# A change to a kernel

A Trainium2 kernel in Tile for eight cores. Each change is traced through the code before it is run; then its result is given, and at the end why.

## The inputs

From the reference program:

~~~python
kernel_name = 'mk_seq_postln_d2_jaxref_r4_33772b'
~~~

The reference program's inputs, by name, type and shape, before any split over the cores:

~~~text
L0_attn_x: bfloat16 [4, 1024, 256]
L0_attn_W_in: bfloat16 [1024, 256]
L0_attn_conv_w: bfloat16 [512, 1, 4]
L0_attn_conv_b: bfloat16 [512]
L0_attn_W_x: bfloat16 [96, 512]
L0_attn_W_dt: bfloat16 [512, 64]
L0_attn_b_dt: bfloat16 [512]
L0_attn_A_log: bfloat16 [512, 16]
L0_attn_W_out: bfloat16 [256, 512]
L0_ffn_w1: bfloat16 [1024, 256]
L0_ffn_b1: bfloat16 [1024]
L0_ffn_w2: bfloat16 [256, 1024]
L0_ffn_b2: bfloat16 [256]
L1_attn_Wq: bfloat16 [256, 256]
L1_attn_Wk: bfloat16 [256, 256]
L1_attn_Wv: bfloat16 [256, 256]
L1_attn_Wo: bfloat16 [256, 256]
L1_attn_bo: bfloat16 [256]
L1_ffn_router_W: bfloat16 [256, 15]
L1_ffn_router_b: bfloat16 [15]
L1_ffn_sW1: bfloat16 [256, 256]
L1_ffn_sb1: bfloat16 [256]
L1_ffn_sW2: bfloat16 [256, 256]
L1_ffn_sb2: bfloat16 [256]
L1_ffn_eW1: bfloat16 [15, 256, 256]
L1_ffn_eb1: bfloat16 [15, 256]
L1_ffn_eW2: bfloat16 [15, 256, 256]
L1_ffn_eb2: bfloat16 [15, 256]
~~~

## The kernel

This version passes the check below.

~~~python
import numpy as np
import ml_dtypes
import concourse.bass as bass
import concourse.tile as tile
from concourse import mybir
from concourse.libnrt import PhysicalAddress, get_dma_mask_from_physical, logical_to_physical_core_id
f32 = mybir.dt.float32
bf = mybir.dt.bfloat16
A = mybir.ActivationFunctionType
ALU = mybir.AluOpType
AX = mybir.AxisListType
f16 = mybir.dt.float16
NEG = -1.0e30
EPS = 1e-5
DVE_C = ()
SAFE = 75.0
FILL = 1900
FILL_T = 1400
TW = 2560
def input_shard_spec():
    return {
        "L0_attn_x": (("core_a", "core_b"), None, None),
        "L0_attn_W_dt": ("hbm", None),
        "L0_attn_b_dt": ("hbm",),
        "L0_attn_A_log": ("hbm", None),
    }
def _tables():
    a = np.arange(128)[:, None]
    b = np.arange(128)[None, :]
    t = np.zeros((2, 128, 20, 128), np.float32)
    for p in range(2):
        tri = np.where(a <= b, 0.0, NEG)
        band = np.where((a <= b) & (a >= b - 64), 0.0, NEG)
        prev = np.where(a >= b + 64, 0.0, NEG)
        for v in range(2):
            t[p, :, v] = tri
            t[p, :, 2 + v] = 0.0 if p == 1 else NEG
            t[p, :, 4 + v] = band
            t[p, :, 6 + v] = prev
            t[p, :, 8 + v] = band
            t[p, :, 10 + v] = prev if p == 1 else NEG
        t[p, :, 12] = tri.T
        t[p, :, 13] = band.T
        t[p, :, 14] = 0.0 if p == 1 else NEG
        t[p, :, 15] = prev.T
        t[p, :, 16] = prev.T if p == 1 else NEG
        t[p, :, 17] = 1.0
        h = np.arange(128) // 16
        t[p, :, 18, 0] = np.where(h % 2 == 0, 0.25, 0.0)
        t[p, :, 18, 1] = np.where(h % 2 == 1, 0.25, 0.0)
        for i in range(8):
            t[p, :, 18, 8 + i] = h == i
    oh = np.zeros((128, 16, 128), np.float32)
    for e in range(16):
        oh[e, e, :] = 1.0
    bft = ml_dtypes.bfloat16
    return np.eye(128, dtype=np.float32).astype(bft), t.astype(bft), oh.astype(bft)
def kernel(tc, ins, outs):
    nc = tc.nc
    idn, tabs, onehot = _tables()
    id_d = nc.inline_tensor(idn, "idn")
    tab_d = nc.inline_tensor(tabs, "tabs")
    oh_d = nc.inline_tensor(onehot, "onehot")
    out = outs[0]
    x_in = ins["L0_attn_x"]
    bc_d = nc.dram_tensor("bc_scratch", [32, 1024], f16)
    from contextlib import ExitStack
    with ExitStack() as st:
        st.enter_context(nc.allow_low_precision("16-bit operands, fp32 accumulation"))
        cst = st.enter_context(tc.sbuf_pool(name="cst", bufs=1))
        wk = st.enter_context(tc.sbuf_pool(name="wk", bufs=2))
        nat = st.enter_context(tc.sbuf_pool(name="nat", bufs=1))
        pp = st.enter_context(tc.psum_pool(name="pp", bufs=1))
        mam = st.enter_context(tc.sbuf_pool(name="mam", bufs=1))
        fst = ExitStack()
        fr = fst.enter_context(tc.sbuf_pool(name="fr", bufs=1))
        PB = {"mm": 3, "yacc": 1, "acc": 2, "S": 2}
        def ptile(tag, shape=(128, 512), dt=f32):
            return pp.tile(list(shape), dt, name=tag, tag=tag, bufs=PB[tag])
        def act_copy(o, i):
            nc.scalar.activation(o, i, A.Copy)
        def dve_copy(o, i):
            nc.vector.tensor_copy(o, i)
        ET = mybir.EngineType
        cols = [0.0]
        def mm_(o_, lhsT, rhs, **kw):
            n_ = 1
            for d_ in rhs.shape[1:]:
                n_ *= d_
            cols[0] += n_ * rhs.shape[0] / 128.0
            nc.tensor.matmul(o_, lhsT=lhsT, rhs=rhs, **kw)
        zt = cst.tile([128, 512], bf, name="zt")
        nc.vector.memset(zt[:], 0.0)
        def filler(o_, n, start):
            for i in range(n):
                mm_(o_, lhsT=zt[:, 0:128], rhs=zt[:], start=start, stop=start)
        def fill_to(o_, target, start=False):
            while cols[0] < target:
                filler(o_, 1, start)
            cols[0] = 0.0
        st.enter_context(tc.manual_schedule(engines={ET.PE, ET.Activation, ET.DVE, ET.Pool, ET.SP}))
        identt = cst.tile([128, 128], bf, name="identt")
        ident = identt[:]
        identh = cst.tile([128, 128], f16, name="identh")
        win = fr.tile([128, 6, 256], bf, name="win")
        W_in = ins["L0_attn_W_in"]
        xn = fr.tile([128, 8, 256], bf, name="xn")
        cw = cst.tile([128, 4, 4], bf, name="cw")
        cb = cst.tile([128, 4], bf, name="cb")
        wx = fr.tile([96, 512], bf, name="wx")
        alog = cst.tile([128, 2, 16], bf, name="alog")
        wdt = fr.tile([128, 2, 64], bf, name="wdt")
        bdt = cst.tile([128, 2], bf, name="bdt")
        wout = nat.tile([128, 2, 512], bf, name="wout")
        xown = cst.tile([128, 4, 256], bf, name="xown")
        tab = cst.tile([128, 20, 128], bf, name="tab")
        w1n = nat.tile([128, 8, 256], bf, name="w1n")
        w2n = nat.tile([128, 2, 1024], bf, name="w2n")
        qkvo_n = nat.tile([128, 4, 2, 256], bf, name="qkvo_n")
        rows = cst.tile([128, 1024 + 256 * 4 + 16], bf, name="rows")
        eb1 = cst.tile([128, 256], bf, name="eb1")
        rw = cst.tile([128, 2, 15], bf, name="rw")
        oh = cst.tile([128, 16, 128], bf, name="oh")
        eb2 = cst.tile([128, 256], bf, name="eb2")
        ew = {}
        def x_load(eng, a, n):
            eng.dma_start(out=xn[:, a:a + n, :], in_=x_in[0, a * 128:(a + n) * 128, :].rearrange("(b p) h -> p b h", p=128))
        nc.scalar.dma_start(out=ident, in_=id_d[:, :])
        nc.sync.dma_start(out=win[:, 0:4, :], in_=W_in[0:512, :].rearrange("(t p) h -> p t h", p=128))
        x_load(nc.scalar, 0, 2)
        nc.sync.dma_start(out=cw[:], in_=ins["L0_attn_conv_w"].rearrange("(t p) o k -> p t (o k)", p=128))
        nc.scalar.dma_start(out=cb[:], in_=ins["L0_attn_conv_b"].rearrange("(t p) -> p t", p=128))
        nc.sync.dma_start(out=wx[:], in_=ins["L0_attn_W_x"][:, :])
        nc.scalar.dma_start(out=alog[:], in_=ins["L0_attn_A_log"].rearrange("(t p) n -> p t n", p=128))
        nc.sync.dma_start(out=wdt[:], in_=ins["L0_attn_W_dt"].rearrange("(t p) r -> p t r", p=128))
        nc.scalar.dma_start(out=bdt[:], in_=ins["L0_attn_b_dt"].rearrange("(t p) -> p t", p=128))
        x_load(nc.sync, 2, 6)
        nc.sync.dma_start(out=w1n[:], in_=ins["L0_ffn_w1"].rearrange("(t p) d -> p t d", p=128))
        nc.sync.dma_start(out=w2n[:], in_=ins["L0_ffn_w2"].rearrange("(t p) d -> p t d", p=128))
        par_s = nc.sync.partition_id() % 2
        par_v = nc.vector.partition_id() % 2
        nc.sync.dma_start(out=win[:, 4:6, :], in_=W_in[bass.ds(par_s * 256 + 512, 256), :].rearrange("(t p) h -> p t h", p=128))
        woi = ins["L0_attn_W_out"].rearrange("(t p) d -> p t d", p=128)
        ro = {}
        def loads_a():
            for s_, off in ((0, par_s * 256), (1, (1 - par_s) * 256)):
                nc.sync.dma_start(out=wout[:, :, s_ * 256:(s_ + 1) * 256], in_=woi[:, :, bass.ds(off, 256)])
            for i, nm in enumerate(("Wq", "Wk", "Wv", "Wo")):
                nc.sync.dma_start(out=qkvo_n[:, i], in_=ins["L1_attn_" + nm].rearrange("(t p) d -> p t d", p=128))
            nc.sync.dma_start(out=xown[:], in_=x_in[0, :, :].rearrange("(j two p) h -> two p j h", p=128, two=2)[bass.ds(par_s, 1), :, :, :].rearrange("o p j h -> p (o j) h"))
            nc.sync.dma_start(out=tab[:], in_=tab_d[bass.ds(par_s, 1), :, :, :].rearrange("o p a b -> p (o a) b"))
            pos = 0
            for nm, src, n in (("b1", ins["L0_ffn_b1"], 1024), ("b2", ins["L0_ffn_b2"], 256), ("bo", ins["L1_attn_bo"], 256),
                               ("sb2", ins["L1_ffn_sb2"], 256), ("rb", ins["L1_ffn_router_b"], 15)):
                nc.sync.dma_start(out=rows[0:1, pos:pos + n], in_=src.rearrange("(o n) -> o n", o=1))
                ro[nm] = rows[:, pos:pos + n]
                pos += n if n != 15 else 16
        def loads_b():
            nc.sync.dma_start(out=rw[:], in_=ins["L1_ffn_router_W"].rearrange("(t p) e -> p t e", p=128))
            nc.sync.dma_start(out=oh[:], in_=oh_d[:, :, :])
            nc.sync.dma_start(out=eb1[0:15, :], in_=ins["L1_ffn_eb1"][:, :])
            nc.sync.dma_start(out=eb1[15:16, :], in_=ins["L1_ffn_sb1"].rearrange("(o n) -> o n", o=1))
            nc.sync.dma_start(out=eb2[0:15, :], in_=ins["L1_ffn_eb2"][:, :])
        def loads_c():
            fst.close()
            late = st.enter_context(tc.sbuf_pool(name="late", bufs=1, reuse_waits="tile"))
            ew[1] = late.tile([128, 16, 2, 256], bf, name="ew1")
            ew[2] = late.tile([128, 16, 2, 256], bf, name="ew2")
            qzs.append(late.tile([128, 4, 2, 2, 128], f16, name="qz1"))
            nc.gpsimd.memset(qzs[1][:], 0.0)
            for dst, a_, b_ in ((ew[1], "eW1", "sW1"), (ew[2], "eW2", "sW2")):
                nc.sync.dma_start(out=dst[:, 0:15].rearrange("p e t h -> p (e t) h"), in_=ins["L1_ffn_" + a_].rearrange("e (t p) h -> p (e t) h", p=128))
                nc.sync.dma_start(out=dst[:, 15], in_=ins["L1_ffn_" + b_].rearrange("(t p) h -> p t h", p=128))
        ones_row = tab[:, 17, :]
        def transpose_to(dst, srcs, width=128, eng=dve_copy, parts=128, tag="mm"):
            dt = srcs[0].dtype
            ps = ptile(tag, (128, len(srcs), 128), dt)
            idt = ident if dt == bf else identh[:]
            for i, s in enumerate(srcs):
                w = s.shape[0]
                nc.tensor.transpose(ps[0:s.shape[1], i, 0:w], s, idt[0:w, 0:w])
            def fin(e=None):
                (e or eng)(dst, ps[0:parts, :, 0:width])
            if eng is None:
                return fin
            fin()
        half = cst.tile([128, 1], f32, name="half")
        xT = fr.tile([128, 2, 8, 128], bf, name="xT")
        winT = fr.tile([128, 2, 6, 128], bf, name="winT")
        wxT = fr.tile([128, 4, 96], bf, name="wxT")
        wdtT = fr.tile([64, 2, 128], bf, name="wdtT")
        cdiag = fr.tile([128, 4, 4, 128], bf, name="cdiag")
        cwf = cst.tile([128, 4, 4], f32, name="cwf")
        cbf = cst.tile([128, 4], f32, name="cbf")
        bdtf = cst.tile([128, 2], f32, name="bdtf")
        Aneg = cst.tile([128, 2, 16], f32, name="Aneg")
        xs = fr.tile([128, 4, 1028], f16, name="xs")
        xc = fr.tile([128, 4, 1024], f16, name="xc")
        res = cst.tile([128, 2, 1024], f16, name="res")
        xd = fr.tile([96, 1024], f16, name="xd")
        delta = cst.tile([128, 2, 1024], f32, name="delta")
        du = cst.tile([128, 2, 1024], f16, name="du")
        xTf = xT[:].rearrange("p k b l -> p k (b l)")
        def xs_mm(t, a, n, eng):
            ps = ptile("mm", (128, n))
            for k in range(2):
                mm_(ps[:], lhsT=winT[:, k, t, :], rhs=xTf[:, k, a:a + n], start=k == 0, stop=k == 1)
            eng(xs[:, t, 3 + a:3 + a + n], ps[:])
        def conv_mm(t, a, n, tag="mm"):
            ps = ptile(tag, (128, n))
            for k in range(4):
                mm_(ps[:], lhsT=cdiag[:, t, k, :], rhs=xs[:, t, a + k:a + k + n], start=k == 0, stop=k == 3)
            nc.scalar.activation(xc[:, t, a:a + n], ps[:], A.Silu, bias=cbf[:, t:t + 1])
        def xdbl_mm(a, n):
            ps = ptile("acc", (128, n))
            for t in range(4):
                mm_(ps[0:96, :], lhsT=wxT[:, t, :], rhs=xc[:, t, a:a + n], start=t == 0, stop=t == 3)
            nc.vector.tensor_copy(xd[:, a:a + n], ps[0:96, :])
            nc.sync.dma_start(out=bc_d[:, a:a + n], in_=xd[64:96, a:a + n])
        def delta_mm(t, a, n):
            ps = ptile("mm", (128, n))
            mm_(ps[:], lhsT=wdtT[:, t, :], rhs=xd[0:64, a:a + n], start=True, stop=True)
            nc.scalar.activation(delta[:, t, a:a + n], ps[:], A.Softplus, bias=bdtf[:, t:t + 1])
        def du_mul(t, a, n):
            nc.vector.tensor_tensor(du[:, t, a:a + n], delta[:, t, a:a + n], xc[:, bass.ds(par_v * 2 + t, 1), a:a + n].rearrange("p o l -> p (o l)"), ALU.mult)
        def res_mm(t, a, n):
            ps = ptile("mm", (128, n))
            for k in range(2):
                mm_(ps[:], lhsT=winT[:, k, 4 + t, :], rhs=xTf[:, k, a:a + n], start=k == 0, stop=k == 1)
            nc.scalar.activation(res[:, t, a:a + n], ps[:], A.Silu)
        fp = ptile("yacc")
        filler(fp[:], 9, True)
        nc.gpsimd.memset(half[:], -0.5)
        nc.gpsimd.memset(rows[:], 0.0)
        nc.gpsimd.memset(eb1[:], 0.0)
        nc.gpsimd.memset(eb2[:], 0.0)
        for t in range(4):
            nc.gpsimd.memset(xs[:, t, 0:3], 0.0)
        nc.scalar.activation(Aneg[:], alog[:], A.Exp)
        al = cst.tile([128, 10], f32, name="al")
        w1s = w1n[:].rearrange("p t d -> p (t d)").bitcast(f16).rearrange("p (t d) -> p t d", t=8)
        w2s = w2n[:].rearrange("p t d -> p (t d)").bitcast(f16).rearrange("p (t d) -> p t d", t=2)
        warm = cst.tile([128, 1], f32, name="warm")
        nc.scalar.activation(warm[:], half[:], A.Silu)
        nc.gpsimd.tensor_copy(cwf[:], cw[:])
        nc.gpsimd.tensor_copy(cbf[:], cb[:])
        nc.gpsimd.tensor_copy(bdtf[:], bdt[:])
        nc.gpsimd.tensor_scalar(Aneg[:], Aneg[:], -1.0, None, ALU.mult)
        transpose_to(winT[:, 0, 0:4], [win[:, t, 0:128] for t in range(4)], eng=act_copy)
        transpose_to(winT[:, 1, 0:4], [win[:, t, 128:256] for t in range(4)], eng=act_copy)
        transpose_to(xT[:, :, 0:2, :], [xn[:, b, k * 128:(k + 1) * 128] for k in range(2) for b in range(2)], eng=None)(
            lambda o, i: nc.vector.tensor_copy(o, i.rearrange("p (k b) l -> p k b l", k=2)))
        for t in range(4):
            for k in range(4):
                nc.vector.tensor_scalar(cdiag[:, t, k, :], ident, cwf[:, t, k:k + 1], None, ALU.mult)
            xs_mm(t, 0, 256, act_copy if t % 2 else dve_copy)
        filler(fp[:], 2, True)
        for t in range(4):
            conv_mm(t, 0, 256, tag="mm")
        transpose_to(wxT[:], [wx[:, t * 128:(t + 1) * 128] for t in range(4)], width=96, tag="S")
        transpose_to(wdtT[:], [wdt[:, t, :] for t in range(2)], parts=64, tag="S")
        nc.vector.tensor_copy(identh[:], ident)
        filler(fp[:], 3, True)
        nc.vector.tensor_reduce(al[:, 0:8], w1n[:], AX.X, ALU.add, apply_absolute_value=True)
        nc.vector.tensor_scalar(al[:, 0:8], al[:, 0:8], 1.0 / 256, None, ALU.mult)
        xdbl_mm(0, 256)
        nc.vector.tensor_reduce(al[:, 8:10], w2n[:], AX.X, ALU.add, apply_absolute_value=True)
        nc.vector.tensor_scalar(al[:, 8:10], al[:, 8:10], 1.0 / 1024, None, ALU.mult)
        filler(fp[:], 3, True)
        for t in range(2):
            delta_mm(t, 0, 256)
        filler(fp[:], 5, True)
        for t in range(2):
            du_mul(t, 0, 256)
        KVW = 256 + 272 + 2
        ysend = cst.tile([128, 4, 256], bf, name="ysend")
        yrecv = cst.tile([128, 4, 256], bf, name="yrecv")
        ykeep = cst.tile([128, 4, 256], bf, name="ykeep")
        kvown = cst.tile([128, 4, KVW], f16, name="kvown")
        kvrecv = cst.tile([128, 5, KVW], f16, name="kvrecv")
        osend = cst.tile([128, 4, 256], bf, name="osend")
        okown = cst.tile([128, 2], f32, name="okown")
        okall = cst.tile([128, 8, 2], f32, name="okall")
        oall = nc.dram_tensor("oall", [4, 8, 128, 256], bf)
        oall2 = nc.dram_tensor("oall2", [4, 8, 128, 256], bf)
        nc.gpsimd.memset(kvrecv[:, 0, :], 0.0)
        coll = st.enter_context(tc.collective(replica_groups=[list(range(8))], shared_outs=[yrecv[:], kvrecv[:, 1:5], okall[:], oall[:, :, :, :], oall2[:, :, :, :]], sems=17))
        sems = list(coll.sems)
        def pair_send(dst, src, sem):
            for arm in tc.SwitchCoreId([mybir.EngineType.Pool], n=128):
                r = arm.logical % 8
                phys = logical_to_physical_core_id(arm.logical - r + (r ^ 1), arm.node_id_4, trn_type="TRN2")
                pa = PhysicalAddress.from_phys(phys)
                coll.remote_dma(dst, src, remote_sem=sem, dma_engine_mask=get_dma_mask_from_physical(arm.pa.phys, phys), pid=pa.pnc, routing_id=pa.rid)
            coll.wait_inc(sem, 16, acquire=[dst], expected_ns=2500)
        hst = cst.tile([128, 2, 16], f32, name="hst")
        free = dict(PB)
        def acq(tag):
            while free[tag] == 0:
                yield
            free[tag] -= 1
        def rel(tag):
            free[tag] += 1
        def ln_a(src):
            stt = wk.tile([128, 6], f32, name="ln_st", tag="ln_st", bufs=4)
            mv = wk.tile([128, 2], f32, name="ln_mv", tag="ln_mv", bufs=4)
            rs = wk.tile([128, 1], f32, name="ln_rs", tag="ln_rs", bufs=4)
            nc.vector.bn_stats(stt[:], src)
            nc.vector.bn_aggr(mv[:], stt[:])
            nc.vector.tensor_scalar(rs[:], mv[:, 1:2], EPS, None, ALU.add)
            nc.gpsimd.tensor_tensor(rs[:], rs[:], half[:], ALU.pow)
            return mv, rs
        def ln_b(dst, src, mr):
            nc.vector.tensor_scalar(dst, src, mr[0][:, 0:1], mr[1][:], ALU.subtract, ALU.mult)
        def to_T(dst, src):
            return transpose_to(dst, [src[:, k * 128:(k + 1) * 128] for k in range(2)], eng=None)
        LC = 256
        NS = 64
        bcg, yacc, dpt, dat, hct = {}, {}, {}, {}, {}
        def mamba_load(c):
            c0 = c * LC
            for g in range(4):
                b_ = mam.tile([128, 4, LC], f16, name="brep", tag="brep", bufs=5)
                c_ = mam.tile([128, 4, LC], f16, name="crep", tag="crep", bufs=5)
                nc.sync.dma_start(out=b_[:], in_=bc_d[4 * g:4 * g + 4, c0:c0 + LC].unsqueeze(0).broadcast_to((128, 4, LC)))
                nc.sync.dma_start(out=c_[:], in_=bc_d[16 + 4 * g:20 + 4 * g, c0:c0 + LC].unsqueeze(0).broadcast_to((128, 4, LC)))
                bcg[c, g] = (b_, c_)
        def m_dbu(p):
            c, pr = divmod(p, 8)
            brep = bcg[c, pr // 2][0]
            dbt = wk.tile([128, 2, 2, LC], f16, name="dbt", tag="dbt", bufs=3)
            n0 = (pr % 2) * 2
            (nc.gpsimd if pr % 4 == 3 else nc.vector).tensor_tensor(
                dbt[:], du[:, :, c * LC:(c + 1) * LC].unsqueeze(1).broadcast_to((128, 2, 2, LC)),
                brep[:, n0:n0 + 2, :].unsqueeze(2).broadcast_to((128, 2, 2, LC)), ALU.mult)
            dpt[p] = dbt
        def m_exp(s):
            c, n = divmod(s, 16)
            da = wk.tile([128, 2, LC], f16, name="da", tag="da", bufs=16)
            for t in range(2):
                nc.scalar.activation(da[:, t], delta[:, t, c * LC:(c + 1) * LC], A.Exp, scale=Aneg[:, t, n:n + 1])
            dat[s] = da
        def m_main(s):
            c, n = divmod(s, 16)
            h = wk.tile([128, 2, LC], bf, name="h", tag="h", bufs=3)
            da, dps = dat.pop(s), dpt[s // 2][:, s % 2]
            for t in range(2):
                init = 0.0 if c == 0 else hst[:, t, n:n + 1]
                nc.vector.tensor_tensor_scan(h[:, t], da[:, t], dps[:, t], init, ALU.mult, ALU.add)
            if c < 3:
                nc.gpsimd.tensor_copy(hst[:, :, n], h[:, :, LC - 1])
            hc = wk.tile([128, 2, LC], bf, name="hc", tag="hc", bufs=4)
            nc.gpsimd.tensor_tensor(hc[:], h[:], bcg[c, n // 4][1][:, n % 4].unsqueeze(1).broadcast_to((128, 2, LC)), ALU.mult)
            hct[s] = hc
        def m_y(s):
            c, n = divmod(s, 16)
            if n == 0:
                yacc[c] = ptile("yacc", (128, 2, LC))
            mm_(yacc[c][:].rearrange("p t l -> p (t l)"), lhsT=ident, rhs=hct.pop(s)[:].rearrange("p t l -> p (t l)"), start=n == 0, stop=n == 15)
        def m_out(c):
            yv = yacc[c][:].rearrange("p t (two l) -> p t two l", two=2)
            rv = res[:, :, c * LC:(c + 1) * LC].rearrange("p t (two l) -> p t two l", two=2)
            for dst, sel in ((ysend, 1 - par_v), (ykeep, par_v)):
                nc.vector.tensor_tensor(dst[:, c, :].rearrange("p (t l) -> p t l", t=2), yv[:, :, bass.ds(sel, 1)].rearrange("p t o l -> p t (o l)"),
                                        rv[:, :, bass.ds(sel, 1)].rearrange("p t o l -> p t (o l)"), ALU.mult)
        woutT = cst.tile([128, 4, 256], bf, name="woutT")
        w1T = cst.tile([128, 2, 8, 128], f16, name="w1T")
        w2T = cst.tile([128, 8, 256], f16, name="w2T")
        qkvoT = cst.tile([128, 4, 2, 256], bf, name="qkvoT")
        qmask = cst.tile([128, 2], f32, name="qmask")
        expctl = {"hold": False}
        def gen_pro():
            transpose_to(xT[:, 0, 2:8, :], [xn[:, b, 0:128] for b in range(2, 8)])
            transpose_to(xT[:, 1, 2:8, :], [xn[:, b, 128:256] for b in range(2, 8)], eng=act_copy)
            yield
            for t in range(4):
                xs_mm(t, 256, 384, act_copy)
            yield
            for t in range(4):
                xs_mm(t, 640, 384, act_copy if t % 2 else dve_copy)
            for k in range(2):
                transpose_to(winT[:, k, 4:6], [win[:, 4 + t, k * 128:(k + 1) * 128] for t in range(2)])
            yield
            for t in range(4):
                conv_mm(t, 256, 384)
            yield
            for t in range(4):
                conv_mm(t, 640, 384)
            yield
            xdbl_mm(256, 384)
            for c in range(2):
                for t in range(2):
                    res_mm(t, c * 512, 512)
            yield
            xdbl_mm(640, 384)
            mamba_load(1)
            for a_ in (256, 640):
                for t in range(2):
                    delta_mm(t, a_, 384)
            yield
            for t in range(2):
                du_mul(t, 256, 384)
            yield
            for t in range(2):
                du_mul(t, 640, 384)
            mark["pro"] = True
        mark = {}
        def gen_weights():
            for i in range(6):
                yield
            while "pro" not in mark:
                yield
            for g in range(2):
                nc.scalar.activation(w1n[:, 4 * g:4 * g + 4], w1n[:, 4 * g:4 * g + 4], A.Sign)
                yield
            for t in range(8):
                nc.vector.tensor_scalar(w1s[:, t], w1n[:, t], al[:, t:t + 1], None, ALU.mult)
            for o in range(2):
                transpose_to(woutT[:, :, o * 128:(o + 1) * 128], [wout[:, o, t * 128:(t + 1) * 128] for t in range(4)], eng=act_copy)
            yield
            for k in range(2):
                for g in range(2):
                    transpose_to(w1T[:, k, 4 * g:4 * g + 4], [w1s[:, 4 * g + t, k * 128:(k + 1) * 128] for t in range(4)], eng=act_copy if g else dve_copy)
                yield
            for g in range(2):
                nc.scalar.activation(w2n[:, g], w2n[:, g], A.Sign)
                yield
            for t in range(2):
                nc.vector.tensor_scalar(w2s[:, t], w2n[:, t], al[:, 8 + t:9 + t], None, ALU.mult)
            mark["w1"] = True
            yield
            for o in range(2):
                for g in range(2):
                    transpose_to(w2T[:, 4 * g:4 * g + 4, o * 128:(o + 1) * 128], [w2s[:, o, (4 * g + t) * 128:(4 * g + t + 1) * 128] for t in range(4)], eng=act_copy if g else dve_copy)
                yield
            nc.vector.tensor_copy(qmask[:], tab[:, 18, 0:2])
            for n_, i in enumerate((1, 2, 0, 3)):
                for f in range(2):
                    transpose_to(qkvoT[:, i, :, f * 128:(f + 1) * 128], [qkvo_n[:, i, f, k * 128:(k + 1) * 128] for k in range(2)], eng=act_copy if f else dve_copy)
                yield
            mark["weights"] = True
        x2b, qm = {}, {}
        cTs = [cst.tile([128, 128], bf, name=f"cT{i}") for i in range(2)]
        qzs = [cst.tile([128, 4, 2, 2, 128], f16, name="qz0")]
        for i in range(2):
            nc.gpsimd.memset(cTs[i][:], 0.0)
        nc.gpsimd.memset(qzs[0][:], 0.0)
        qabs = cst.tile([8, 2, 4], f32, name="qabs")
        nc.gpsimd.memset(kvown[:, :, 528:530], 0.0)
        def gen_front(j):
            while "w1" not in mark:
                yield
            yield from acq("acc")
            o = ptile("acc", (128, 256))
            mm_(o[:], lhsT=ident, rhs=xown[:, j, :], start=True, stop=False)
            for t in range(2):
                mm_(o[:], lhsT=ykeep[:, j, t * 128:(t + 1) * 128], rhs=woutT[:, t, :], start=False, stop=False)
            for t in range(2):
                mm_(o[:], lhsT=yrecv[:, j, t * 128:(t + 1) * 128], rhs=woutT[:, 2 + t, :], start=False, stop=t == 1)
            mr = ln_a(o[:])
            yield
            x1 = wk.tile([128, 256], f16, name="x1", tag="x1")
            ln_b(x1[:], o[:], mr)
            rel("acc")
            x1T = wk.tile([128, 2, 128], f16, name="x1T", tag="x1T")
            yield
            yield from acq("mm")
            to_T(x1T[:], x1)(act_copy)
            rel("mm")
            yield
            yield from acq("mm")
            yield from acq("mm")
            hT = wk.tile([128, 8, 128], f16, name="hT", tag="hT")
            pss = []
            for g in range(2):
                ps = ptile("mm", (128, 4, 128))
                for m in range(4):
                    mm = 4 * g + m
                    mm_(ps[:, m, :], lhsT=ro["b1"][:, mm * 128:(mm + 1) * 128], rhs=ones_row, start=m == 0, stop=False)
                for m in range(4):
                    mm = 4 * g + m
                    for k in range(2):
                        mm_(ps[:, m, :], lhsT=w1T[:, k, mm, :], rhs=x1T[:, k, :], start=False, stop=m == 3 and k == 1)
                pss.append(ps)
            for g in range(2):
                nc.scalar.activation(hT[:, 4 * g:4 * g + 4, :], pss[g][:], A.Gelu)
            rel("mm")
            rel("mm")
            yield from acq("acc")
            o = ptile("acc", (128, 256))
            mm_(o[:], lhsT=ident, rhs=x1[:], start=True, stop=False)
            mm_(o[:], lhsT=ones_row, rhs=ro["b2"], start=False, stop=False)
            yield
            while "weights" not in mark:
                yield
            for k in range(8):
                mm_(o[:], lhsT=hT[:, k, :], rhs=w2T[:, k, :], start=False, stop=k == 7)
            mr = ln_a(o[:])
            yield
            x2 = cst.tile([128, 256], f16, name=f"x2_{j}")
            ln_b(x2[:], o[:], mr)
            rel("acc")
            x2b[j] = x2
            x2T = wk.tile([128, 2, 128], f16, name="x2T", tag="x2T")
            yield
            yield from acq("mm")
            to_T(x2T[:], x2)(act_copy)
            rel("mm")
            yield
            kv = kvown[:, j, :]
            va = kv[:, 256:528].rearrange("p (h d) -> p h d", d=17)
            nc.gpsimd.tensor_copy(va[:, :, 16], tab[:, 17, 0:16])
            sq = wk.tile([128, 2, 2, 128], bf, name="sq", tag="sq")
            yield from acq("mm")
            ps = ptile("mm", (128, 2, 128))
            for f in range(2):
                for k in range(2):
                    mm_(ps[:, f, :], lhsT=qkvoT[:, 1, k, f * 128:(f + 1) * 128], rhs=x2T[:, k, :], start=(f == 0 and k == 0), stop=(f == 1 and k == 1))
            act_copy(kv[:, 0:256], ps[:].rearrange("p f q -> p (f q)"))
            nc.scalar.activation(sq[:, 0], ps[:], A.Square)
            rel("mm")
            yield from acq("mm")
            ps = ptile("mm", (128, 256))
            for k in range(2):
                mm_(ps[:], lhsT=x2T[:, k, :], rhs=qkvoT[:, 2, k, :], start=k == 0, stop=k == 1)
            act_copy(va[:, :, 0:16], ps[:].rearrange("p (h d) -> p h d", d=16))
            rel("mm")
            yield from acq("mm")
            ps = ptile("mm", (128, 2, 128))
            for f in range(2):
                for k in range(2):
                    mm_(ps[:, f, :], lhsT=qkvoT[:, 0, k, f * 128:(f + 1) * 128], rhs=x2T[:, k, :], start=(f == 0 and k == 0), stop=(f == 1 and k == 1))
            nc.scalar.activation(sq[:, 1], ps[:], A.Square)
            q = cst.tile([128, 2, 2, 128], f16, name=f"q_{j}")
            for v in range(2):
                nc.vector.tensor_scalar(q[:, v], ps[:], qmask[:, v:v + 1], None, ALU.mult)
            rel("mm")
            yield
            yield from acq("mm")
            ps = ptile("mm", (8, 2, 2, 128))
            mm_(ps[:].rearrange("p a f q -> p (a f q)"), lhsT=tab[:, 18, 8:16], rhs=sq[:].rearrange("p a f q -> p (a f q)"), start=True, stop=True)
            nc.vector.tensor_reduce(kv[0:8, 528:530], ps[:, 0], AX.X, ALU.max)
            nc.vector.tensor_reduce(qabs[:, :, j], ps[:, 1], AX.X, ALU.max)
            rel("mm")
            qm[j] = q
            for rg in range(4):
                nc.sync.dma_start(out=qzs[j % 2][rg * 32:rg * 32 + 32, rg], in_=q[rg * 32:rg * 32 + 32])
            send_kv(j)
            mark["kv", j] = True
        def gen_attn(j, at):
            while ("kv", j) not in mark:
                yield
            yield
            while j > 0 and ("attn", j - 1) not in mark:
                yield
            kprev = wk.tile([128, 264], f16, name="kprev", tag="kprev")
            nc.vector.tensor_copy(kprev[:, 0:128], kvrecv[:, bass.ds(par_v + j, 1), 128:256].rearrange("p o f -> p (o f)"))
            nc.vector.tensor_copy(kprev[:, 128:264], kvrecv[:, bass.ds(par_v + j, 1), 392:528].rearrange("p o f -> p (o f)"))
            yield from acq("acc")
            ov = ptile("acc", (128, 16, 17))
            work = []
            for rg in range(4):
                for i in range(j + 1):
                    work.append((rg, 0, i, 0 if i == j else None))
            for rg in range(4):
                work.append((rg, 1, j, 8 if j == 0 else 4))
            nw = len(work)
            pts = {}
            def pv(w):
                rg, f, vs, pT = pts.pop(w)
                for v in range(2):
                    hh = rg * 2 + v
                    for c in range(2):
                        mm_(ov[:, f * 8 + hh, :], lhsT=pT[:, c, v, :], rhs=vs[c][:, hh * 17:(hh + 1) * 17],
                                         start=w == 0 and v == 0 and c == 0, stop=w == nw - 1 and v == 1 and c == 1)
            for w, (rg, f, i, m) in enumerate(work):
                r0 = rg * 32
                rhs = qzs[j % 2][:, rg, :, f, :]
                if f == 0:
                    ks = [kvown[:, i, 0:128], kvrecv[:, i + 1, 0:128]]
                    vs = [kvown[:, i, 256:392], kvrecv[:, i + 1, 256:392]]
                else:
                    ks = [kvown[:, j, 128:256], kprev[:, 0:128]]
                    vs = [kvown[:, j, 392:528], kprev[:, 128:264]]
                tag = "S"
                s = ptile(tag, (128, 2, 256))
                if m is not None:
                    mm_(s[:].rearrange("p a b -> p (a b)"), lhsT=ident, rhs=tab[:, m:m + 4, :].rearrange("p a b -> p (a b)"), start=True, stop=False)
                for c in range(2):
                    mm_(s[:, c, :].rearrange("p (v q) -> p v q", v=2), lhsT=ks[c], rhs=rhs, start=m is None and c == 0, stop=c == 1)
                if w > 1:
                    pv(w - 2)
                pT = wk.tile([128, 2, 2, 128], bf, name="pT", tag="pT", bufs=4)
                nc.scalar.activation(pT[:].rearrange("p c v q -> p (c v q)"), s[:].rearrange("p a b -> p (a b)"), A.Exp)
                pts[w] = (rg, f, vs, pT)
                if w % 2 and j < 3:
                    yield
            pv(nw - 2)
            pv(nw - 1)
            rc = wk.tile([128, 16], f32, name="rc16", tag="rc16")
            nc.vector.reciprocal(rc[:], ov[:, :, 16])
            nc.vector.tensor_tensor(at[:].rearrange("p (h d) -> p h d", d=16), ov[:, :, 0:16], rc[:].unsqueeze(2).broadcast_to((128, 16, 16)), ALU.mult)
            rel("acc")
            mark["attn", j] = True
        def attn_slow(j, at):
            for h in range(16):
                f, hh = h // 8, h % 8
                rg, v = hh // 2, hh % 2
                r0 = rg * 32
                ql = qm[j][r0:r0 + 32, v, f, :]
                ks = []
                if h < 8:
                    for i in range(j + 1):
                        ks.append((kvown[:, i, :], 12 if i == j else None))
                    for i in range(j + 1):
                        ks.append((kvrecv[:, i + 1, :], 14 if i == j else None))
                else:
                    kp = wk.tile([128, KVW], f16, name="kprevs", tag="kprevs", bufs=1)
                    nc.vector.tensor_copy(kp[:], kvrecv[:, bass.ds(par_v + j, 1), :].rearrange("p o f -> p (o f)"))
                    ks = [(kvown[:, j, :], 13), (kp[:], 16 if j == 0 else 15)]
                nk = len(ks)
                ss = []
                mx = wk.tile([128, 2], f32, name="mx", tag="mx")
                for a in range(0, nk, 4):
                    s = ptile("S", (128, 4, 128))
                    part = ks[a:a + 4]
                    for i, (buf, m) in enumerate(part):
                        last = i == len(part) - 1
                        mm_(s[:, i, :], lhsT=ql, rhs=buf[r0:r0 + 32, f * 128:(f + 1) * 128], start=i == 0, stop=last and m is None, tile_position=(r0, 0))
                        if m is not None:
                            mm_(s[:, i, :], lhsT=ident, rhs=tab[:, m, :], start=False, stop=last)
                    nc.vector.tensor_reduce(mx[:, a // 4:a // 4 + 1], s[:, 0:len(part), :], AX.XY, ALU.max, negate=True)
                    ss.append((s, len(part)))
                if len(ss) == 2:
                    nc.vector.tensor_tensor(mx[:, 0:1], mx[:, 0:1], mx[:, 1:2], ALU.min)
                ov = ptile("acc", (128, 17))
                for a, (s, w) in enumerate(ss):
                    pr = wk.tile([128, 4, 128], bf, name="pr", tag="pr", bufs=1)
                    nc.scalar.activation(pr[:, 0:w, :], s[:, 0:w, :], A.Exp, bias=mx[:, 0:1])
                    pT = wk.tile([128, 2, 2, 128], bf, name="pT", tag="pT", bufs=4)
                    pTv = pT[:].rearrange("p c v q -> p (c v) q")
                    transpose_to(pTv[:, 0:w, :], [pr[:, i, :] for i in range(w)])
                    for i in range(w):
                        mm_(ov[:], lhsT=pTv[:, i, :], rhs=ks[4 * a + i][0][:, 256 + h * 17:256 + (h + 1) * 17], start=a == 0 and i == 0, stop=4 * a + i == nk - 1)
                rc = wk.tile([128, 1], f32, name="rc", tag="rc")
                nc.vector.reciprocal(rc[:], ov[:, 16:17])
                nc.vector.tensor_scalar(at[:, h * 16:(h + 1) * 16], ov[:, 0:16], rc[:], None, ALU.mult)
        def gen_moe(j, at, dst, sem, tail=False):
            aT = wk.tile([128, 2, 128], f16, name="aT", tag="aT")
            yield
            yield from acq("mm")
            to_T(aT[:], at)(act_copy)
            rel("mm")
            yield
            yield from acq("acc")
            o = ptile("acc", (128, 256))
            mm_(o[:], lhsT=ident, rhs=x2b[j][:], start=True, stop=False)
            mm_(o[:], lhsT=ones_row, rhs=ro["bo"], start=False, stop=False)
            for k in range(2):
                mm_(o[:], lhsT=aT[:, k, :], rhs=qkvoT[:, 3, k, :], start=False, stop=k == 1)
            mr = ln_a(o[:])
            yield
            x3 = wk.tile([128, 256], f16, name="x3", tag="x3")
            ln_b(x3[:], o[:], mr)
            rel("acc")
            x3T = wk.tile([128, 2, 128], f16, name="x3T", tag="x3T")
            yield
            yield from acq("mm")
            to_T(x3T[:], x3)(act_copy)
            rel("mm")
            yield
            yield from acq("mm")
            lg = ptile("mm", (128, 15))
            mm_(lg[:], lhsT=ones_row, rhs=ro["rb"], start=True, stop=False)
            for k in range(2):
                mm_(lg[:], lhsT=x3T[:, k, :], rhs=rw[:, k, :], start=False, stop=k == 1)
            m8 = wk.tile([128, 8], f32, name="m8", tag="m8")
            nc.vector.max(m8[:], lg[:])
            nm = wk.tile([128, 2], f32, name="nm", tag="nm")
            nc.vector.tensor_scalar(nm[:, 0:1], m8[:, 0:1], -1.0, None, ALU.mult)
            ex = wk.tile([128, 15], f32, name="ex", tag="ex")
            yield
            nc.scalar.activation(ex[:], lg[:], A.Exp, bias=nm[:, 0:1], accum_out=nm[:, 1:2])
            nc.vector.reciprocal(nm[:, 1:2], nm[:, 1:2])
            keep = wk.tile([128, 15], f32, name="keep", tag="keep")
            nc.vector.tensor_scalar(keep[:], lg[:], m8[:, 2:3], nm[:, 1:2], ALU.is_ge, ALU.mult)
            rel("mm")
            cwt = wk.tile([128, 16], bf, name="cwt", tag="cwt")
            nc.vector.tensor_tensor(cwt[:, 0:15], keep[:], ex[:], ALU.mult)
            nc.gpsimd.tensor_copy(cwt[:, 15:16], tab[:, 17, 0:1])
            cT = cTs[j % 2]
            yield
            yield from acq("mm")
            ps = ptile("mm", (16, 128), bf)
            nc.tensor.transpose(ps[:], cwt[:], ident)
            nc.vector.tensor_copy(cT[0:16, :], ps[:])
            rel("mm")
            yield
            crp = wk.tile([128, 16, 128], bf, name="crp", tag="crp", bufs=1)
            for g in range(4):
                yield from acq("mm")
                ps = ptile("mm", (128, 4, 128))
                for e in range(4):
                    mm_(ps[:, e, :], lhsT=oh[:, 4 * g + e, :], rhs=cT[:], start=e == 0, stop=e == 3)
                (dve_copy if tail and g % 2 else act_copy)(crp[:, 4 * g:4 * g + 4, :], ps[:])
                rel("mm")
                if g % 2 and not tail:
                    yield
            yield from acq("acc")
            o = ptile("acc", (128, 256))
            mm_(o[:], lhsT=ident, rhs=x3[:], start=True, stop=False)
            mm_(o[:], lhsT=ones_row, rhs=ro["sb2"], start=False, stop=False)
            mm_(o[:], lhsT=cT[:], rhs=eb2[:], start=False, stop=False)
            hms = {}
            def second(e):
                hm = hms.pop(e)
                for a in range(2):
                    for k in range(2):
                        mm_(o[:], lhsT=hm[:, a, k, :], rhs=ew[2][:, e + a, k, :], start=False, stop=(e == 14 and a == 1 and k == 1))
            for e in range(0, 16, 2):
                tag = "S"
                ps = ptile(tag, (128, 2, 2, 128))
                for m in range(2):
                    mm_(ps[:, :, m, :], lhsT=eb1[:, m * 128:(m + 1) * 128], rhs=oh[:, e:e + 2, :], start=m == 0, stop=False)
                    for a in range(2):
                        for k in range(2):
                            mm_(ps[:, a, m, :], lhsT=ew[1][:, e + a, k, m * 128:(m + 1) * 128], rhs=x3T[:, k, :], start=False, stop=(m == 1 and a == 1 and k == 1))
                if e > 2:
                    second(e - 4)
                hm = wk.tile([128, 2, 2, 128], bf, name="hm", tag="hm", bufs=3)
                hms[e] = hm
                cb_ = crp[:, e:e + 2, :].unsqueeze(2).broadcast_to((128, 2, 2, 128))
                if tail:
                    nc.scalar.activation(hm[:], ps[:], A.Relu)
                    nc.vector.tensor_tensor(hm[:], hm[:], cb_, ALU.mult)
                elif e % 6 == 4:
                    nc.scalar.activation(hm[:], ps[:], A.Relu)
                    nc.vector.tensor_tensor(hm[:], hm[:], cb_, ALU.mult)
                    yield
                else:
                    nc.scalar.activation(hm[:], ps[:], A.Relu)
                    nc.gpsimd.tensor_tensor(hm[:], hm[:], cb_, ALU.mult)
                    yield
            second(12)
            if not tail:
                yield
            second(14)
            mr = ln_a(o[:])
            yield
            ln_b(osend[:, j, :], o[:], mr)
            rel("acc")
            inc = coll.remote_dma_broadcast_einops(dst[j], osend[:, j, :], remote_sem=sem, repeat="R p f -> S R p f")
            coll.wait_inc(sem, inc, acquire=[dst[j]])
            nc.sync.dma_start(out=out[:, :, :].rearrange("b (j r) h -> j b r h", r=256)[j], in_=dst[j].rearrange("(b two) p h -> b (two p) h", two=2))
        def guard():
            qx = wk.tile([8, 2], f32, name="qx", tag="qx")
            km = wk.tile([8, 2], f32, name="km", tag="km")
            k2 = wk.tile([8, 2], f32, name="k2", tag="k2")
            okb = wk.tile([8, 2], bf, name="okb", tag="okb")
            nc.vector.tensor_reduce(qx[:], qabs[:], AX.X, ALU.max)
            nc.vector.tensor_reduce(km[:], kvown[0:8, :, 528:530].rearrange("p j f -> p f j"), AX.X, ALU.max)
            nc.vector.tensor_reduce(k2[:], kvrecv[0:8, 1:5, 528:530].rearrange("p j f -> p f j"), AX.X, ALU.max)
            nc.vector.tensor_tensor(km[:], km[:], k2[:], ALU.max)
            nc.vector.tensor_tensor(qx[:], qx[:], km[:], ALU.mult)
            nc.vector.tensor_scalar(okb[:], qx[:], 16.0 * SAFE * SAFE, None, ALU.is_le)
            ps = ptile("mm", (128, 2))
            mm_(ps[:], lhsT=tab[0:8, 17, :], rhs=okb[:], start=True, stop=True)
            nc.vector.tensor_reduce(okown[:, 0:1], ps[:], AX.X, ALU.add)
            nc.vector.tensor_copy(okown[:, 1:2], okown[:, 0:1])
            inc = coll.remote_dma_broadcast_einops(okall[:], okown[:], remote_sem=sems[16], repeat="R p f -> S p R f")
            coll.wait_inc(sems[16], inc, acquire=[okall[:]])
        def guard_flag():
            tot = cst.tile([128, 1], f32, name="tot")
            nc.vector.tensor_reduce(tot[:], okall[:, :, 0], AX.X, ALU.add)
            flag = cst.tile([128, 1], mybir.dt.int32, name="flag")
            nc.vector.tensor_scalar(flag[:], tot[:], 127.5, None, ALU.is_ge)
            return flag
        def send_y(c):
            pair_send(yrecv[:, c:c + 1, :], ysend[:, c:c + 1, :], sems[c])
        def send_kv(c):
            pair_send(kvrecv[:, 1 + c:2 + c, :], kvown[:, c:c + 1, :], sems[4 + c])
        ats = {}
        def gen_post(c):
            m_out(c)
            send_y(c)
            yield
            yield
            yield from gen_front(c)
            if c == 3:
                guard()
            ats[c] = wk.tile([128, 256], f16, name="at", tag="at")
            yield from gen_attn(c, ats[c])
            while c > 0 and ("moe", c - 1) not in mark:
                yield
            yield from gen_moe(c, ats[c], oall, sems[8 + c], tail=bool(mark.get("tail")))
            mark["moe", c] = True
        mamba_load(0)
        loads_a()
        loads_b()
        active = [gen_pro(), gen_weights()]
        def advance():
            for g in list(active):
                try:
                    next(g)
                except StopIteration:
                    active.remove(g)
        ptr = {"exp": 0}
        def exps(upto):
            while ptr["exp"] <= min(upto, NS - 1) and (ptr["exp"] < 16 or "pro" in mark or not expctl["hold"]):
                m_exp(ptr["exp"])
                ptr["exp"] += 1
        m_dbu(0)
        exps(15)
        for s_ in range(NS):
            c, n = divmod(s_, 16)
            if s_ >= 2:
                m_y(s_ - 2)
            if s_ % 16 == 1 and s_ > 2:
                active.append(gen_post(c - 1))
            if s_ % 16 == 6 and 1 <= c <= 2:
                mamba_load(c + 1)
            if not expctl["hold"]:
                exps(s_ + 3 if c > 0 else 15)
            else:
                exps(s_)
            if s_ % 2 == 0 and s_ + 2 < NS and (s_ // 2 + 1) % 4 == 3:
                m_dbu(s_ // 2 + 1)
            m_main(s_)
            if s_ % 2 == 0 and s_ + 2 < NS and (s_ // 2 + 1) % 4 != 3:
                m_dbu(s_ // 2 + 1)
            advance()
            if s_ >= 2 and (s_ - 2) % 16 != 15:
                fill_to(yacc[(s_ - 2) // 16][:].rearrange("p t l -> p (t l)"), FILL)
            if "pro" in mark and not ew:
                loads_c()
        m_y(NS - 2)
        m_y(NS - 1)
        mark["tail"] = True
        active.append(gen_post(3))
        ft = ptile("yacc")
        while active:
            active.reverse()
            advance()
            active.reverse()
            fill_to(ft[:], FILL_T, True)
        def run(g):
            for _ in g:
                pass
        flag = guard_flag()
        rv = nc.values_load(flag[0:1, 0:1], min_val=0, max_val=1)
        with tc.If(rv == 0):
            for j in range(4):
                at2 = wk.tile([128, 256], f16, name="at", tag="at")
                attn_slow(j, at2)
                run(gen_moe(j, at2, oall2, sems[12 + j], tail=True))
~~~

## The check

Each version is built for the chip and then run in the instruction-level simulator with its race detector on. The run must end, and the outputs must be finite and agree with the reference within bounds. A version can fail by a data race, a semaphore race, a deadlock, NaN or inf, wrong values, a read of memory that it has not written, or a refusal by the build. The simulator fills memory that was never written with NaN and refuses most reads of bytes that still belong to an earlier tile. Tile gives a tile its slot at its first write; tiles of one tag take their slots in the order in which the code first writes them, while other ready work may be reordered; a deadlock over slots is found when the kernel is built.

## Change 1, to the kernel above

~~~diff
--- before.py
+++ after.py
@@ -168,7 +168,19 @@
             ew[2] = late.tile([128, 16, 2, 256], bf, name="ew2")
             qzs.append(late.tile([128, 4, 2, 2, 128], f16, name="qz1"))
             nc.gpsimd.memset(qzs[1][:], 0.0)
-            for dst, a_, b_ in ((ew[1], "eW1", "sW1"), (ew[2], "eW2", "sW2")):
+            def piece(dst, a_, b_, g):
+                nc.gpsimd.memset(dst[:, 4 * g, 0, 0:1], 0.0)
+                if g < 3:
+                    nc.sync.dma_start(out=dst[:, 4 * g:4 * g + 4].rearrange("p e t h -> p (e t) h"), in_=ins["L1_ffn_" + a_][4 * g:4 * g + 4].rearrange("e (t p) h -> p (e t) h", p=128))
+                else:
+                    nc.sync.dma_start(out=dst[:, 12:15].rearrange("p e t h -> p (e t) h"), in_=ins["L1_ffn_" + a_][12:15].rearrange("e (t p) h -> p (e t) h", p=128))
+                    nc.sync.dma_start(out=dst[:, 15], in_=ins["L1_ffn_" + b_].rearrange("(t p) h -> p t h", p=128))
+            for g in range(4):
+                pend.append(lambda g=g: piece(ew[1], "eW1", "sW1", g))
+                pend.append(lambda g=g: piece(ew[2], "eW2", "sW2", g))
+        pend = []
+        def unused():
+            for dst, a_, b_ in ():
                 nc.sync.dma_start(out=dst[:, 0:15].rearrange("p e t h -> p (e t) h"), in_=ins["L1_ffn_" + a_].rearrange("e (t p) h -> p (e t) h", p=128))
                 nc.sync.dma_start(out=dst[:, 15], in_=ins["L1_ffn_" + b_].rearrange("(t p) h -> p t h", p=128))
         ones_row = tab[:, 17, :]
@@ -340,13 +352,18 @@
             for t in range(2):
                 nc.scalar.activation(da[:, t], delta[:, t, c * LC:(c + 1) * LC], A.Exp, scale=Aneg[:, t, n:n + 1])
             dat[s] = da
-        def m_main(s):
+        hcur = {}
+        def m_scan(s, t):
             c, n = divmod(s, 16)
-            h = wk.tile([128, 2, LC], bf, name="h", tag="h", bufs=3)
-            da, dps = dat.pop(s), dpt[s // 2][:, s % 2]
-            for t in range(2):
-                init = 0.0 if c == 0 else hst[:, t, n:n + 1]
-                nc.vector.tensor_tensor_scan(h[:, t], da[:, t], dps[:, t], init, ALU.mult, ALU.add)
+            if t == 0:
+                hcur[s] = wk.tile([128, 2, LC], bf, name="h", tag="h", bufs=3)
+            h = hcur[s]
+            init = 0.0 if c == 0 else hst[:, t, n:n + 1]
+            nc.vector.tensor_tensor_scan(h[:, t], dat[s][:, t], dpt[s // 2][:, s % 2, t], init, ALU.mult, ALU.add)
+        def m_hc(s):
+            c, n = divmod(s, 16)
+            h = hcur.pop(s)
+            dat.pop(s)
             if c < 3:
                 nc.gpsimd.tensor_copy(hst[:, :, n], h[:, :, LC - 1])
             hc = wk.tile([128, 2, LC], bf, name="hc", tag="hc", bufs=4)
@@ -381,6 +398,8 @@
             for k in range(2):
                 transpose_to(winT[:, k, 4:6], [win[:, 4 + t, k * 128:(k + 1) * 128] for t in range(2)])
             yield
+            for i in range(4):
+                yield
             for t in range(4):
                 conv_mm(t, 256, 384)
             yield
@@ -593,7 +612,7 @@
                 pT = wk.tile([128, 2, 2, 128], bf, name="pT", tag="pT", bufs=4)
                 nc.scalar.activation(pT[:].rearrange("p c v q -> p (c v q)"), s[:].rearrange("p a b -> p (a b)"), A.Exp)
                 pts[w] = (rg, f, vs, pT)
-                if w % 2 and j < 3:
+                if j < 3:
                     yield
             pv(nw - 2)
             pv(nw - 1)
@@ -733,7 +752,7 @@
                 if tail:
                     nc.scalar.activation(hm[:], ps[:], A.Relu)
                     nc.vector.tensor_tensor(hm[:], hm[:], cb_, ALU.mult)
-                elif e % 6 == 4:
+                elif e % 6 != 4:
                     nc.scalar.activation(hm[:], ps[:], A.Relu)
                     nc.vector.tensor_tensor(hm[:], hm[:], cb_, ALU.mult)
                     yield
@@ -810,7 +829,8 @@
                 m_exp(ptr["exp"])
                 ptr["exp"] += 1
         m_dbu(0)
-        exps(15)
+        E0 = [4, 6, 8, 10, 12, 14, 15]
+        exps(3)
         for s_ in range(NS):
             c, n = divmod(s_, 16)
             if s_ >= 2:
@@ -819,20 +839,28 @@
                 active.append(gen_post(c - 1))
             if s_ % 16 == 6 and 1 <= c <= 2:
                 mamba_load(c + 1)
-            if not expctl["hold"]:
-                exps(s_ + 3 if c > 0 else 15)
+            if s_ < 16:
+                exps(E0[min(s_, 6)])
+                if "pro" in mark:
+                    exps(s_ + 4)
             else:
-                exps(s_)
+                exps(s_ + 4)
             if s_ % 2 == 0 and s_ + 2 < NS and (s_ // 2 + 1) % 4 == 3:
                 m_dbu(s_ // 2 + 1)
-            m_main(s_)
+            m_scan(s_, 0)
+            if s_ >= 16:
+                advance()
+            m_scan(s_, 1)
+            m_hc(s_)
             if s_ % 2 == 0 and s_ + 2 < NS and (s_ // 2 + 1) % 4 != 3:
                 m_dbu(s_ // 2 + 1)
             advance()
             if s_ >= 2 and (s_ - 2) % 16 != 15:
-                fill_to(yacc[(s_ - 2) // 16][:].rearrange("p t l -> p (t l)"), FILL)
+                fill_to(yacc[(s_ - 2) // 16][:].rearrange("p t l -> p (t l)"), FILL if s_ > 12 else 0)
             if "pro" in mark and not ew:
                 loads_c()
+            if ew and pend and s_ % 2 == 0:
+                pend.pop(0)()
         m_y(NS - 2)
         m_y(NS - 1)
         mark["tail"] = True
~~~

### Trace

1. The diff in order.
 - `loads_c` and `piece`: the two big `ew` loads become eight pieces in `pend`. Each piece is a one-column Pool memset and one or two SP DMAs into `ew[1]` or `ew[2]` (pool `late`). `unused` is never called.
 - `m_main` splits into `m_scan(s, t)` and `m_hc(s)`, with the `h` tile held in `hcur`.
 - `gen_pro`: four bare yields before the convolutions.
 - `gen_attn`: a yield after every work item when `j < 3`.
 - `gen_moe`: the multiply moves from Pool to DVE for most `e`.
 - Main loop: the exp schedule follows `E0` and then `s_ + 4`. A second `advance()` runs between the two scans when `s_ >= 16`. Filler is off up to step 12. One piece is popped at each even step.

2. Pieces. `pend = []` is bound before `loads_c` is called, so the closure resolves. `[4 * g:4 * g + 4]` gives 4 experts, 8 (e t) rows of 256, matching the destination; g = 3 gives 3 experts plus the shared one. Each DMA over 4g overlaps its own memset, so it waits for Pool. The `dst[:, 15]` DMA follows on the same SP queue, whose sequencer has already waited. Pops run at s_ = 12, 14, ..., 26. This closes if `gen_moe(0)` reads `ew` after 26, which step 5 settles.

3. Scan split. `dpt[s // 2][:, s % 2, t]` is the old `dps[:, t]`. `dat.pop(s)` comes after both scans, and `hst[:, :, n]` is written after both. `h` has 3 buffers and one new tile per step. This closes.

4. Exps and `gen_pro`. `E0` gives 4, 6, 8, ..., 15, always at least s_. `gen_pro` resumes once per step below 16: transposes at s0, xs at s1 and s2, bare yields at s3 to s6, convolutions at s7 and s8, xdbl at s9, xdbl with `mamba_load(1)` and delta at s10, du at s11 and s12, with "pro" marked at s12. `m_exp(16)` comes first at s13, after delta. `m_dbu(8)` comes at s14, after du and the load. This closes.

5. Pace of the first post stage, with a and b for the two advances of a step from s16 on. `gen_weights` passes "pro" at s12: sign at s12 and s13, w1s at s14, w1T at s15 and s16a, sign at s16b and s17a, "w1" at s17b, w2T at s18a and s18b, qkvoT at s19a to s20b, "weights" at s21a.
 `gen_post(0)` is appended at s17: `m_out` at s17a, idle at s17b. `gen_front(0)` then runs: first o at s18a, x1 at s18b, x1T at s19a, hT at s19b, waiting at s20a and s20b, second o at s21a, x2 at s21b, x2T at s22a, k, v and q at s22b. At s23a come the four `nc.sync.dma_start(out=qzs[j % 2]...` and `send_kv(0)`. `gen_attn(0)` emits its first work item at s23b. Eight items end at s27a, so the first expert read is after s27; step 2 closes.

6. What stands before the `qzs` DMAs on SP? Instructions are issued in code order under `manual_schedule` for SP, PE, DVE, Pool and Activation. `mamba_load(2)` is emitted at the top of s22 (`s_ % 16 == 6`), ahead of the s23a DMAs. It writes four `brep` and four `crep` tiles, `bufs=5` each. Call a `crep` tile (chunk, group).
 - Chunk 0 holds four slots. (1,0) takes the fifth; (1,1), (1,2), (1,3) take those of (0,0), (0,1), (0,2).
 - (2,0) takes the slot of (0,3). (2,1) needs (1,0) free, after hc(16..19). (2,2) needs (1,1), after hc(20..23). (2,3) needs (1,2), after hc(24..27).
 So the last `crep` DMA of `mamba_load(2)` cannot start before the Pool multiply hc(27), and SP stays there. Question: does hc(27) depend on anything behind it on SP?

7. What hc(27) needs. `hc` has `bufs=4`, and a slot frees only when `m_y` has read the tile on PE. `m_y(s)` is emitted at the top of step s + 2. With y(18) to y(21) done, the slots hold hc(22) to hc(25). hc(26) needs y(22); Pool is in order, so hc(27) stands behind hc(26) and itself needs y(23).
 y(21) is emitted at the top of s23, y(22) at the top of s24.

8. What stands before y(22) on PE. At s23b `gen_attn(0)` emits work item 0: the table matmul, then `lhsT=ks[c], rhs=rhs` with `rhs = qzs[j % 2][:, rg, :, f, :]`. That reads `qzs[0]`, written by the s23a SP DMAs. The Trainium skill says matmuls start and complete in program order, so y(22) cannot pass this matmul.

9. The ring: SP is at `crep` (2,3), waiting for hc(27). Pool is at hc(26), waiting for y(22). PE is at the first attention score matmul, waiting for the `qzs` DMA, which is behind `crep` (2,3) on SP. Each edge is fixed by code order or by a tile slot.
 Could a slot be found elsewhere? The five `crep` slots then hold (1,2), (1,3), (2,0), (2,1), (2,2). (1,3) is needed by hc(28..31) and chunk 2 is used from s32, so no slot is free earlier. Could exp(27) or the scans matter? exp(27) is emitted at the top of s23 and is not needed for the ring.

10. Cross-check with the version before the change, to see that the count does not forbid that one too. There "pro" falls at s8, "weights" at s22, and `gen_front(0)` with one advance per step runs s19 to s27. The `qzs` DMAs come at s27 and the first attention item at s28, after y(26) at the top of s28. hc(27) needs only y(23), already ahead of the attention matmul on PE. SP clears and no ring forms. The doubled advance pulls the attention item from s28 to s23b, while the load stays at s22.

11. The remaining places. `hm` keeps at most two live tiles with `bufs=3`; its DVE multiply is bf16 in SBUF, a legal form already used in the tail. `pT` has at most three live of four; `pts` is consumed serially. `m_out(0)` at s17a follows y(15), and yacc[1] is first written at s18. `fill_to(..., 0)` emits nothing and resets `cols`. No further fault is seen.

12. Weighing: the pieces, the scan split and the exp schedule hold. The ring of step 9 does not depend on timing, because it is made of in-order queues and slot counts. The forecast is a deadlock over the `crep` and `hc` slots around steps 22 to 27, found at the build or as a stop.

Verdict before the run: it deadlocks (chance of passing: 6 in 100).

### Result

The version deadlocked.

~~~text
concourse.bass_interp.DeadlockException: Deadlock detected!
Tile crep_1151 (needed by I-1153, InstDMACopy from kernel.py::338) is waiting for a slot of tag 'crep' (without tag= or offset=, a tile's tag is its name) of pool 'mam' (bufs=5); all of that tag's slots are held by crep_1139, crep_1143, crep_1147, crep_654, crep_658.
Tile hc_1431 (needed by I-1432, InstTensorTensor from kernel.py::370) is waiting for a slot of tag 'hc' (without tag= or offset=, a tile's tag is its name) of pool 'wk' (bufs=4); all of that tag's slots are held by hc_1165, hc_1340, hc_1366, hc_1401.
If the tiles on a line above must be live at the same time, raise bufs= for their tag or give some of them another tag.
Core 0, ins I-1192, InstDMACopy from kernel.py::174 deadlocked waiting for instruction I-1153, InstDMACopy from kernel.py::338 to start in instruction I-1192
Core 0, ins I-1203, InstDMACopy from kernel.py::566 deadlocked waiting for instruction I-1192, InstDMACopy from kernel.py::174 to start in instruction I-1203
Core 0, ins I-1204, InstDMACopy from kernel.py::566 deadlocked waiting for instruction I-1203, InstDMACopy from kernel.py::566 to start in instruction I-1204
Core 0, ins I-1205, InstDMACopy from kernel.py::566 deadlocked waiting for instruction I-1204, InstDMACopy from kernel.py::566 to start in instruction I-1205
Core 0, ins I-1348, InstMatmult from kernel.py::91 deadlocked waiting for instruction I-1203, InstDMACopy from kernel.py::566 to complete in instruction I-1348
Core 0, ins I-1349, InstMatmult from kernel.py::91 deadlocked waiting for instruction I-1203, InstDMACopy from kernel.py::566 to complete in instruction I-1349
Core 0, ins I-1349, InstMatmult from kernel.py::91 deadlocked waiting for instruction I-1348, InstMatmult from kernel.py::91 to start in instruction I-1349
Core 0, ins I-1351, InstActivation from kernel.py::613 deadlocked waiting for instruction I-1349, InstMatmult from kernel.py::91 to complete in instruction I-1351
[cut]
~~~

## Trying a fix

Step 9 found this ring: `crep_1151`, needed by I-1153, holds up SP; `hc_1431` waits on Pool; I-1348 waits for I-1203 from line 566. A repair must emit `mamba_load` after its last slot's reader; `s_ % 16 == 12` does, without further buffers.

~~~diff
--- before.py
+++ after.py
@@ -838,5 +838,5 @@
             if s_ % 16 == 1 and s_ > 2:
                 active.append(gen_post(c - 1))
-            if s_ % 16 == 6 and 1 <= c <= 2:
+            if s_ % 16 == 12 and 1 <= c <= 2:
                 mamba_load(c + 1)
             if s_ < 16:
~~~

At the top of s28 and s44 the last `crep` slot waits for hc(27) and hc(43), already emitted, and their `hc` slots for y(23) and y(39), also emitted. The first `m_dbu` of the next chunk comes at s30 and s46, after the load. The risk is a second fault, hidden so far, in the denser interleaving of attention and experts; counts of the other tags show none, so a pass is likely. Chance of passing: 85 in 100.

The patched version passed the check.

The run confirms that the moved load removes the deadlock and that no second fault hides behind it in this check; the patched version was not run on a chip. The patch cures the fault and keeps all of change 1. It gives up six steps of prefetch: the groups whose slots were already free also wait until step 28 or 44. The "must" of the try is too strong: this ring also opens if the `qzs` DMAs do not stand behind the load on SP. They could, for example, be issued from `nc.scalar`, which that run did not test.

## Why change 1 failed

The rule is that a load which waits for a slot must not stand, on an in-order queue, ahead of a DMA that an earlier PE instruction needs when the slot's last reader waits for later PE work. It comes from in-order issue, slot counts and the matmul's wait for the data of that DMA. Before the change the same load stood at step 22, but the first score matmul came at step 28, behind the `m_y` that the reader needed.

The build stops while the instructions are being ordered, so no program exists and nothing reaches a chip.

The trace in hindsight. The forecast was right. Steps 6 to 9 decided it; step 5 supplied the pace. One sentence of step 9 is too narrow: the edge from the score matmul to the `qzs` DMA is a data dependence, neither code order nor a tile slot. The ring stands all the same.

The message settles step 9. It also shows a piece DMA of step 22, from line 174, between the load and the `qzs` DMAs on SP, a link that the trace left out without harm.

Step 10 explains the passing kernel, whose pass is shown. Steps 2 to 4 and 11 are borne out by the patched version, which keeps the pieces, the scan split and the exp schedule.

To carry over. When a change makes generators advance more often per loop step, recount where each DMA wait and matmul falls relative to loads emitted at fixed steps. Where a load waiting for a slot stands on a queue ahead of a DMA that a PE instruction needs, check that the slot's last reader does not wait for PE work behind that instruction.
